# A change to a kernel

A Trainium2 kernel in raw Bass. Each change is traced through the code before it is run; then its result is given, and at the end why.

## The inputs

The reference program's inputs, by name, type and shape:

~~~text
x: float32 [8, 128, 256]
ctx_2048: float32 [8, 128, 256]
g_xattn: float32 [2]
g_ffn: float32 [2]
L0_xattn_ln_w: float32 [256]
L0_xattn_ln_b: float32 [256]
L0_xattn_wq: float32 [2048, 256]
L0_xattn_wq_scale: float32 []
L0_xattn_q_in_scale: float32 [256]
L0_xattn_wqx: float32 [2048, 256]
L0_xattn_wqx_scale: float32 []
L0_xattn_qx_in_scale: float32 [256]
L0_xattn_wk: float32 [1024, 256]
L0_xattn_wk_scale: float32 []
L0_xattn_k_in_scale: float32 [256]
L0_xattn_wv: float32 [1024, 256]
L0_xattn_wv_scale: float32 []
L0_xattn_v_in_scale: float32 [256]
L0_xattn_w_kv_x: float32 [2048, 256]
L0_xattn_qln_w: float32 [128]
L0_xattn_qln_b: float32 [128]
L0_xattn_kln_w: float32 [128]
L0_xattn_kln_b: float32 [128]
L0_xattn_qxln_w: float32 [128]
L0_xattn_qxln_b: float32 [128]
L0_xattn_kxln_w: float32 [128]
L0_xattn_kxln_b: float32 [128]
L0_xattn_wproj: float32 [256, 4096]
L0_xattn_proj_w_scale: float32 []
L0_xattn_proj_in_scale: float32 []
L0_xattn_proj_smooth: float32 [4096]
L0_ffn_Wg: float32 [8, 256]
L0_ffn_W1: float32 [8, 176, 256]
L0_ffn_W2: float32 [8, 176, 256]
L0_ffn_W3: float32 [8, 256, 176]
L1_xattn_WQ: float32 [128, 128]
L1_xattn_WK: float32 [128, 128]
L1_xattn_WV: float32 [128, 128]
L1_ffn_gate_weight: float32 [8, 256]
L1_ffn_wi: float32 [8, 256, 1024]
L1_ffn_wo: float32 [8, 1024, 256]
~~~

## The kernel

This version passes the check below. Parts that the changes do not touch are left out, as marked.

~~~python
import concourse.bass as bass
from concourse import mybir
from contextlib import ExitStack
F32 = mybir.dt.float32
F32R = mybir.dt.float32r
BF16 = mybir.dt.bfloat16
U16 = mybir.dt.uint16
U32 = mybir.dt.uint32
ALU = mybir.AluOpType
ACT = mybir.ActivationFunctionType
AX = mybir.AxisListType
P = 128
NB, DM = 8, 256
KD = DM // P
G, DH = 8, 128
EPS = 1e-5
CONSTS = (-0.5, EPS, 0.5, 1.0 / DH, 0.25, 0.5, 1.0 / DM, 0.25)
FP8_MAX = 448.0
PARAM_COLS = dict(ln_w=KD, ln_b=KD, in_scale=4 * KD, w_scale=4, q_w=1, q_b=1, k_w=1, k_b=1,
                  qx_w=1, qx_b=1, kx_w=1, kx_b=1, smooth=4 * G, g_xattn=2, g_ffn=2, proj_in=1, proj_w=1)
NPARAM = sum(PARAM_COLS.values())
E0, H0 = 8, 176
HID = E0 * H0
NJ = HID // P
TB = 512
NBLK, TPB = NB * P // TB, TB // P
E1, I1, CAP = 8, 1024, 160
NI = I1 // P
HALF = CAP // 2
TABLE_COLS = dict(mask=3 * P, iota_e=E1, tri=P)
NTABLE = sum(TABLE_COLS.values())
def flamingo(nc, x_in, ctxT_in, params_in, wqkv_in, wkvx_in, wproj_in, ident_in, w12_in, w3_in, wg_in, sel_in,
             table_in, ctx_in, wqkv1_in, gw_in, wiwo_in, out):
    es = ExitStack()
    with es:
        sems = {}
        def sem(name):
            return es.enter_context(nc.semaphore(name))
        def wait(eng, s, value):
            if isinstance(value, int) and value <= 0:
                return
            eng.wait_ge(s, value)
        top = [(nc.sbuf_base + 63) // 64 * 64]
        def place(name, shape, dt, at=None):
            size = 1
            for n in shape[1:]:
                size *= n
            size = (size * (2 if dt in (BF16, U16) else 4) + 31) // 32 * 32
            if at is None:
                at = top[0]
                top[0] += size
            return nc.alloc_sbuf_tensor_at(name, list(shape), dt, offset=at)
        X = place("X", [P, NB, DM], F32)
        ctx_at = top[0]
        CTXT = place("CTXT", [P, NB, KD, P], F32)
# ... lines 56 to 61 left out
        def param(name, j=None, n=1):
            a, b = col[name]
            return prm[:, a:b] if j is None else prm[:, a + j:a + j + n]
# ... lines 65 to 69 left out
        WH = place("WH", [P, G, KD, 768], F32R)
        WL = place("WL", [P, G, KD, 768], F32R)
        WX = place("WX", [P, G, KD, 256], F32)
        region1_end = slot_wp = top[0]
        WP = place("WP", [P, G, 4, DM], BF16)
# ... lines 75 to 77 left out
        QT = place("QT", [P, 2, 4, P], F32)
        KT = place("KT", [P, 2, 2, P], F32)
        V = place("V", [P, G, 2, DH], F32)
        prob = place("prob", [P, 2, 4, P], F32)
        PT = place("PT", [P, 2, 4, P], F32)
        stage = place("stage", [P, 3, 768], F32)
        XQ = place("XQ", [P, 4, KD, P], F32R)
        CT = place("CT", [P, KD, P], F32)
# ... lines 86 to 91 left out
        CAT = place("CAT", [P, 2, 4, P], BF16)
# ... lines 93 to 105 left out
        PS = es.enter_context(nc.psum_tensor("PS", [P, 8, 512], F32))
# ... lines 107 to 109 left out
        def over(name, shape, dt=F32):
            nonlocal at
            size = 1
            for n in shape[1:]:
                size *= n
            t = place(name, shape, dt, at=at)
            at += (size * (2 if dt in (BF16, U16) else 4) + 31) // 32 * 32
            return t
# ... lines 118 to 125 left out
        SLOT = 4 * (KD * I1 + NI * DM)
# ... lines 127 to 130 left out
        WI = [place(f"WI{e}", [P, KD, I1], F32, at=slots[e]) for e in range(E1)]
        WO = [place(f"WO{e}", [P, NI, DM], F32, at=slots[e] + 4 * KD * I1) for e in range(E1)]
        at = slot_rest + SLOT
        N = over("N", [P, NB, DM])
        NT = over("NT", [P, KD, NB * P])
        table = over("table", [P, NTABLE])
        tcol, n = {}, 0
# ... lines 138 to 140 left out
        WG = over("WG", [P, KD, E0])
        GW = over("GW", [P, KD, E1])
# ... lines 143 to 145 left out
        zeros = over("zeros", [P, DM])
# ... lines 147 to 154 left out
        tri = over("tri", [P, P], BF16)
        ones = over("ones", [P, P], BF16)
# ... lines 157 to 160 left out
        NTH = place("NTH", [P, KD, NB * P], F32R, at=slot_rest)
        NTL = place("NTL", [P, KD, NB * P], F32R, at=slot_rest + 4 * KD * NB * P)
        WTE = over("WTE", [16, NB * P], F32R)
        SEL = over("SEL", [16, HID], F32R)
        selraw_at = at
        sA = over("sA", [P, 2, TB])
        tB = over("tB", [P, 2, TB])
        HHH = over("HHH", [P, 2, TB], F32R)
        HHL = over("HHL", [P, 2, TB], F32R)
# ... lines 170 to 173 left out
        CTX = place("CTX", [P, NB, DM], F32, at=ctx_at)
        at = work_at
        assert 2 * KD * NB * P <= KD * I1 + NI * DM
        QK = over("QK", [P, 2, 2, DM])
        VT = over("VT", [P, 2, 2, P])
# ... lines 179 to 184 left out
        DT = over("DT", [P, 2, KD, CAP])
        ET = over("ET", [P, 2, KD, CAP])
        HM = over("HM", [P, NI, CAP])
        DIN = over("DIN", [P, E1, 2, DM])
        EO = place("EO", [HALF, 2, 2, DM], F32, at=ctx_at)
        assert at <= nc.sbuf_usable_end, at
        GR = place("GR", [P, NB, DM], F32, at=region2)
        ein = nc.dram_tensor("ein", [E1 * CAP, DM], F32, kind="Internal").ap()
        eout = nc.dram_tensor("eout", [E1 * CAP, DM], F32, kind="Internal").ap()
# ... lines 194 to 213 left out
        MARKS = ("sums", "diff", "d2", "scaled", "var", "eps", "rstd")
        h_marks, ln_marks = [[sem(f"{kind}_{m}") for m in MARKS] for kind in ("heads", "ln")]
        hstd, ln_rstd = h_marks[-1], ln_marks[-1]
        MEAN, RSTD = 4, 8
        norm5_done, nbias_done, negative_done = sem("norm5_done"), sem("nbias_done"), sem("negative_done")
        LATER = 2 * NB
# ... lines 220 to 224 left out
        Z = {n: sem(n) for n in names}
# ... lines 226 to 234 left out
        LAG_NORM, LAG_T, LAG_S, LAG_EXP, LAG_PT, LAG_O, LAG_ROUND, LAG_F = 1, 2, 3, 4, 5, 6, 7, 8
        def schedule(eng, step):
            for g in range(G):
                step(0, g, 0)
            with eng.Fori(1, NB - 1) as b:
                for g in range(G):
                    step(b, g, 1)
            for g in range(G):
                step(NB - 1, g, 2)
            for g in range(LAG_F):
                step(NB, g, 3)
        def unit(b, g, lag, kind):
            if kind == 0 and g < lag or kind == 3 and g >= lag:
                return None
            ub = b if g >= lag else b - 1
            return G * b + (g - lag), (g - lag) % G, ub
        LAG_SC, LAG_SM, LAG_VT, LAG_PV, LAG_N3, LAG_G3 = 1, 2, 3, 4, 5, 6
        def schedule1(step):
            for n in range(NB + LAG_G3):
                step(n, lambda lag, n=n: n - lag if 0 <= n - lag < NB else None)
        EARLY = NB - 1
        PARTS = [range(EARLY), range(EARLY, NB), range(TPB), range(TPB, NB)] + [range(b, b + 1) for b in range(NB)]
        BANKS = ((0, 3), (3, 3), (6, 2))
# ... lines 258 to 260 left out
        def _(sp):
# ... lines 262 to 277 left out
            def expert_weights(e):
                sp.dma_start(WI[e][:, :, :], wiwo_in[e, :, 0:KD * I1].rearrange("p (k i) -> p k i", k=KD))\
                    .then_inc(wiwo_in_s[e], 16)
                sp.dma_start(WO[e][:, :, :], wiwo_in[e, :, KD * I1:].rearrange("p (c o) -> p c o", c=NI))\
                    .then_inc(wiwo_in_s[e], 16)
# ... lines 283 to 286 left out
            sp.wait_ge(P_done, NB * G)
            sp.dma_start(WG[:, :, :], wg_in).then_inc(Z["wg_in_s"], 16)
            sp.dma_start(table[:, :], table_in).then_inc(Z["table_in_s"], 16)
            sp.dma_start(GW[:, :, :], gw_in).then_inc(Z["gw_in_s"], 16)
# ... lines 291 to 296 left out
            expert_weights(2)
            sp.wait_ge(Z["zeroed"], 1)
            for e in range(E1):
                for h in range(2):
                    at = CAP * e + HALF * h
                    sp.dma_start(ein[at:at + HALF], zeros[0:HALF, :]).then_inc(ein_zero, 16)
            sp.wait_ge(Z["w12h"], NJ)
            sp.wait_ge(Z["w12l"], NJ)
            expert_weights(3)
            sp.wait_ge(Z["y_done"], NBLK * NJ)
            for e in (0, 4, 5, 6):
                expert_weights(e)
# ... lines 309 to 323 left out
        def _(pool):
# ... lines 325 to 328 left out
            def mean_rstd(u, rows, stats, n, kind, ready, marks, negative=None, ready_at=None):
# ... lines 330 to 332 left out
                pool.wait_ge(ready, ready_at or u + 1)
                tt(rows(3, 1), stats(1, 1), stats(4, 1), ALU.subtract).then_inc(hdiff, 1)
                tt(rows(0, 2), stats(1, 2), stats(4, 2), ALU.add).then_inc(hsums, 1)
                pool.wait_ge(hdiff, u + 1)
                tt(rows(2, 1), rows(3, 1), rows(3, 1), ALU.mult).then_inc(hd2, 1)
                pool.wait_ge(hsums, u + 1)
                pool.wait_ge(hd2, u + 1)
                tt(rows(4, 3), rows(0, 3), const(2 + 3 * kind, 3), ALU.mult).then_inc(hscaled, 1)
                if negative is not None:
                    tt(negative, rows(0, 1)[:, 0, n - 1:n], consts[:, 0, 0:1], ALU.mult).then_inc(negative_done, 1)
                pool.wait_ge(hscaled, u + 1)
                tt(rows(7, 1), rows(5, 1), rows(6, 1), ALU.add).then_inc(hvar, 1)
                pool.wait_ge(hvar, u + 1)
                tt(rows(9, 1), rows(7, 1), const(1, 1), ALU.add).then_inc(heps, 1)
                pool.wait_ge(heps, u + 1)
                tt(rows(8, 1), rows(9, 1), const(0, 1), ALU.pow).then_inc(hrstd, 1)
            def heads(u, r):
                wait(pool, norm_done, u - 1)
                wait(pool, norm5_done, u - 1)
                mean_rstd(u, lambda i, m: sm[:, r, i:i + m], lambda i, m: st[:, r, :, i:i + m]
                          .rearrange("p n f -> p f n"), 6, 0, stats_done, h_marks, negative=nbias[:, r, 0:1])
                pool.wait_ge(hstd, u + 1)
                pool.wait_ge(negative_done, u + 1)
                nc.gpsimd.tensor_tensor(nbias[:, r, 1:2], nbias[:, r, 0:1], sm[:, r, RSTD, 5:6], ALU.mult)\
                    .then_inc(nbias_done, 1)
            def batch_rstd(c, j):
                mean_rstd(2 * c + j, lambda i, m: lsm[:, j, i:i + m].unsqueeze(2),
                          lambda i, m: lst[:, j, i:i + m].unsqueeze(2), 1, 1, ln_stats, ln_marks)
            def part_rstd(u):
                t0, t1 = PARTS[u][0], PARTS[u][-1] + 1
                mean_rstd(LATER + u, lambda i, m: sm8[:, i:i + m, t0:t1], lambda i, m: st8[:, t0:t1, i:i + m]
                          .rearrange("p n f -> p f n"), t1 - t0, 1, st_done, ln_marks,
                          ready_at=u + 1)
            batch_rstd(0, 0)
            batch_rstd(0, 1)
            def step(b, g, kind):
                if kind == 0 and g < 4:
                    nc.gpsimd.dma_start(WP[:, 2 * g:2 * g + 2], wproj_in[:, 2 * g:2 * g + 2]).then_inc(wp_in[g], 16)
                at = unit(b, g, LAG_NORM, kind)
                if at:
                    heads(at[0], at[1] % 2)
                if kind < 2 and g < 2:
                    batch_rstd(b + 1, g)
                if kind == 3 and g == 0:
                    part_rstd(0)
# ... lines 378 to 402 left out
        def _(act):
# ... lines 404 to 407 left out
            def split_high(n):
                g, k = divmod(n, KD)
                act.wait_ge(stage_in[n % 3], 16 * (n // 3 + 1))
                for t, (a, b) in enumerate(((0, 256), (256, 384), (384, 512), (512, 768))):
                    last = nc.scalar.activation(WH[:, g, k, a:b], stage[:, n % 3, a:b], ACT.Identity,
                                                scale=wsc[:, t * KD + k:t * KD + k + 1])
                last.then_inc(wh_done, 1)
            def evacuate_projection(u, g):
                wait(act, norm_done, u - 1)
                wait(act, norm5_done, u - 1)
                wait(act, O_done, u - 6)
                act.wait_ge(P_done, u + 1)
                nc.scalar.activation(raw[:, g % 2], pP[:, :, 0:384], ACT.Identity)
                nc.scalar.activation(V[:, g], pP[:, :, 384:512], ACT.Identity).then_inc(evP_done, 1)
            def exponentials(u, g):
                wait(act, PT_done, u - 1)
                act.wait_ge(max_done, u + 1)
                for j in range(4):
                    last = nc.scalar.activation(prob[:, g % 2, j], pS[:, j], ACT.Exp, bias=nmax[:, g % 2, j:j + 1],
                                                accum_out=psum_[:, g % 2, j:j + 1])
                last.then_inc(exp_done, 1)
            def evacuate_queries(u, g):
                wait(act, S_done, u - 1)
                act.wait_ge(T_done, u + 1)
                for j in range(2):
                    last = nc.scalar.activation(QT[:, g % 2, 2 * j:2 * j + 2].rearrange("p j s -> p (j s)"),
                                                pTq[:, 256 * j:256 * j + 256], ACT.Identity,
                                                scale=qaff[:, 2 * j:2 * j + 1], bias=qaff[:, 2 * j + 1:2 * j + 2])
                last.then_inc(evTq_done, 1)
            def evacuate_keys(u, g):
                wait(act, S_done, u - 1)
                for j, name in enumerate(("k", "kx")):
                    last = nc.scalar.activation(KT[:, g % 2, j], pTk[:, P * j:P * j + P], ACT.Identity,
                                                scale=param(name + "_w"), bias=param(name + "_b"))
                last.then_inc(evTk_done, 1)
            def normalise_last(u, g):
                wait(act, T_done, u - 1)
                act.wait_ge(nbias_done, u + 1)
                nc.scalar.activation(nrm[:, g % 2, 5], raw[:, g % 2, 1, 2 * DH:3 * DH], ACT.Identity,
                                     scale=sm[:, g % 2, RSTD, 5:6], bias=nbias[:, g % 2, 1:2]).then_inc(norm5_done, 1)
            def prep_lnT(c):
                wait(act, qi_y, c)
                for k in range(KD):
                    last = nc.scalar.activation(lnT[:, k], pTk[:, 256 + P * k:256 + P * k + P], ACT.Identity,
                                                scale=param("ln_w", k), bias=param("ln_b", k))
                last.then_inc(lnT_done, 1)
            def out_scale(u, g):
                wait(act, cat_done, u - 1)
                act.wait_ge(O_done, u + 1)
                for j in range(4):
                    last = nc.scalar.activation(cy[:, g % 2, P * j:P * j + P], pO[:, j], ACT.Identity,
                                                scale=rsm[:, 4 * g + j:4 * g + j + 1])
                last.then_inc(co_y, 1)
            def evacuate_probs(u, g):
                wait(act, O_done, u - 1)
                act.wait_ge(PT_done, u + 1)
                nc.scalar.activation(PT[:, g % 2], pPT[:, :, :], ACT.Identity).then_inc(evPT_done, 1)
            def tokens_transposed(u, dst, done):
                act.wait_ge(Z["n_T"], u + 1)
                for t0, t1 in ((0, TPB), (TPB, EARLY)) if u == 0 else ((EARLY, NB),):
                    src = PS[:, t0 // TPB:t0 // TPB + 3:2, P * (t0 % TPB):P * (t0 % TPB + t1 - t0)]
                    last = nc.scalar.activation(dst[:, :, P * t0:P * t1], src, ACT.Identity)
                last.then_inc(done, 1)
            def split_w12_high(j):
                c = slice(P * j, P * j + P)
                nc.scalar.activation(W12H[:, :, :, c], W12[:, :, :, c], ACT.Identity).then_inc(Z["w12h"], 1)
            def split_w3_high(j):
                nc.scalar.activation(W3H[:, j], W3[:, j], ACT.Identity).then_inc(Z["w3h"], 1)
            for n in range(KD):
# ... lines 477 to 481 left out
            def step(b, g, kind):
                if kind == 0 and g + 1 < G:
                    for k in range(KD):
                        split_high((g + 1) * KD + k)
# ... lines 486 to 494 left out
                if t:
                    evacuate_queries(t[0], t[1])
                    if kind < 2 and g == 3:
                        prep_lnT(b + 1)
                    evacuate_keys(t[0], t[1])
                hd = unit(b, g, LAG_NORM, kind)
                if hd:
                    normalise_last(hd[0], hd[1])
                if kind == 3 and g == 2:
                    tokens_transposed(0, NT, Z["nt_raw"])
            schedule(act, step)
            tokens_transposed(0, NTH, Z["nt_hi"])
            act.wait_ge(Z["w12_in_s"], 16 * KD)
            act.wait_ge(Z["w3_in_s"], 16)
            for j in range(4):
                split_w12_high(j)
                split_w3_high(j)
            tokens_transposed(1, NT, Z["nt_raw"])
            tokens_transposed(1, NTH, Z["nt_hi"])
            act.wait_ge(Z["gap_done"], 1)
            nc.scalar.activation(r8[:, 1], r8[:, 0], ACT.Exp).then_inc(Z["gap_exp"], 1)
            for j in range(4, NJ):
                split_w12_high(j)
                split_w3_high(j)
            act.wait_ge(Z["sel_done"], 1)
            for v in range(NBLK * NJ):
                act.wait_ge(Z["ab_done"], v + 1)
                if v >= 2:
                    act.wait_ge(Z["tb_done"], v - 1)
                nc.scalar.activation(sA[:, v % 2], PS[:, v % 2], ACT.Silu).then_inc(Z["silu_done"], 1)
                if v >= 2:
                    act.wait_ge(Z["y_done"], v - 1)
                act.wait_ge(Z["hh_raw"], v + 1)
                nc.scalar.activation(HHH[:, v % 2], tB[:, v % 2], ACT.Identity).then_inc(Z["hh_hi"], 1)
            def step1(n, live):
                b = live(LAG_SM)
                if b is not None:
                    q = b % 2
                    act.wait_ge(Z["nmax1"], b + 1)
                    nc.scalar.activation(pr[:, q, 0], pr[:, q, 0], ACT.Exp, bias=nm1[:, q, 0:1],
                                         accum_out=sm1[:, q, 0:1])
                    nc.scalar.activation(pr[:, q, 1:3], pr[:, q, 1:3], ACT.Exp, bias=nm1[:, q, 1:2],
                                         accum_out=sm1[:, q, 1:2]).then_inc(Z["exp1"], 1)
                b = live(LAG_G3)
                if b is not None:
                    act.wait_ge(Z["n_T"], b + 3)
                    nc.scalar.activation(NT[:, :, P * b:P * b + P],
                                         PS[:, 6, DM * (b % 2):DM * (b % 2) + DM].rearrange("p (k s) -> p k s", k=KD),
                                         ACT.Identity).then_inc(Z["nt_raw"], 1)
                b = live(LAG_VT)
                if b is not None:
                    wait(act, Z["pv1"], b - 1)
                    act.wait_ge(Z["t1_done"], b + 1)
# ... lines 548 to 561 left out
            def tokens_out(e):
                wait(act, Z["H_done"], 3 * (e - 1))
                act.wait_ge(Z["D_done"], e + 1)
                nc.scalar.activation(DT[:, e % 2], PS[:, 0, 0:KD * CAP].rearrange("p (k c) -> p k c", k=KD),
                                     ACT.Identity).then_inc(Z["dt_ev"], 1)
            def outputs_out(e):
                wait(act, Z["Y_done"], e - 1)
                act.wait_ge(Z["E_done"], e + 1)
                for m in range(KD):
                    last = nc.scalar.activation(ET[:, e % 2, m], PS[:, (4, 6)[m], 0:CAP], ACT.Identity)
                last.then_inc(Z["et_ev"], 1)
# ... lines 573 to 584 left out
        def _(dve):
# ... lines 586 to 599 left out
            def prep_stats(c):
                wait(dve, n1_done, c)
                dve.wait_ge(x_in_s[0 if isinstance(c, int) and c == 0 else 1], 16)
                nc.vector.bn_stats(lst[:, 0], X[:, c, :]).then_inc(ln_stats, 1)
            def prep_norm1(c):
                dve.wait_ge(ln_rstd, 2 * c + 1)
                nc.vector.tensor_scalar(n12[:, 0], X[:, c, :], lsm[:, 0, MEAN:MEAN + 1], lsm[:, 0, RSTD:RSTD + 1], ALU.subtract, ALU.mult)\
                    .then_inc(n1_done, 1)
                dve.wait_ge(n1_done, c + 1)
                nc.vector.bn_stats(lst[:, 1], n12[:, 0]).then_inc(ln_stats, 1)
            def prep_norm2(c):
                dve.wait_ge(ln_rstd, 2 * c + 2)
                nc.vector.tensor_scalar(n12[:, 1], n12[:, 0], lsm[:, 1, MEAN:MEAN + 1], lsm[:, 1, RSTD:RSTD + 1], ALU.subtract, ALU.mult)\
                    .then_inc(n2_done, 1)
            def clip(y, done):
                nc.vector.tensor_scalar(y, y, FP8_MAX, -FP8_MAX, ALU.min, ALU.max).then_inc(done, 1)
            def exponent(y, m, clip_done, done, n):
                dve.wait_ge(clip_done, n)
                nc.vector.tensor_scalar(m.bitcast(U16), y.bitcast(U16), 0x7F80, None, ALU.bitwise_and)\
                    .then_inc(done, 1)
            def magic(m, and_done, done, n):
                dve.wait_ge(and_done, n)
                nc.vector.tensor_scalar(m.bitcast(U16), m.bitcast(U16), float(0x3C80), float(0x0240), ALU.max, ALU.add)\
                    .then_inc(done, 1)
            def add_magic(y, m, m_done, done, n):
                dve.wait_ge(m_done, n)
                nc.vector.tensor_tensor(y, y, m, ALU.add).then_inc(done, 1)
            def prep_scale(c):
                dve.wait_ge(lnT_done, c + 1)
                dve.wait_ge(rsc_done, 1)
                nc.vector.tensor_tensor(qy[:, :].rearrange("p (t k s) -> p t k s", t=4, k=KD),
                                        lnT[:, :, :].unsqueeze(1).broadcast_to([P, 4, KD, P]),
                                        rsc[:, :].rearrange("p (t k) -> p t k", t=4).unsqueeze(3)
                                        .broadcast_to([P, 4, KD, P]), ALU.mult).then_inc(qi_y, 1)
            def prep_round(c):
                dve.wait_ge(qi_y, c + 1)
                clip(qy[:, :], qi_clip)
                exponent(qy[:, :], qm[:, :], qi_clip, qi_and, c + 1)
                magic(qm[:, :], qi_and, qi_m, c + 1)
                add_magic(qy[:, :], qm[:, :], qi_m, qi_t, c + 1)
            def prep_finish(c):
                wait(dve, P_done, G * c)
                dve.wait_ge(qi_t, c + 1)
                nc.vector.tensor_tensor(XQ[:, :, :, :].rearrange("p t k s -> p (t k s)"), qy[:, :], qm[:, :],
                                        ALU.subtract)
                dve.wait_ge(ctx_in_s[0 if isinstance(c, int) and c == 0 else 1], 16)
                nc.vector.tensor_copy(CT[:, :, :], CTXT[:, c]).then_inc(xq_done, 1)
            def split_low(n):
                g, k = divmod(n, KD)
                dve.wait_ge(wh_done, n + 1)
                for t, (a, b) in enumerate(((0, 256), (256, 384), (384, 512), (512, 768))):
                    last = nc.vector.scalar_tensor_tensor(WL[:, g, k, a:b], stage[:, n % 3, a:b],
                                                          wsc[:, t * KD + k:t * KD + k + 1],
                                                          WH[:, g, k, a:b].bitcast(F32), ALU.mult, ALU.subtract)
                last.then_inc(wl_done, 1)
            def maxima(u, g):
                wait(dve, exp_done, u - 1)
                dve.wait_ge(S_done, u + 1)
                nc.vector.tensor_reduce(nmax[:, g % 2], pS[:, :, :], AX.X, ALU.max, negate=True).then_inc(max_done, 1)
            def head_stats(u, g):
                wait(dve, hstd, u - 1)
                dve.wait_ge(evP_done, u + 1)
                for i in range(6):
                    last = nc.vector.bn_stats(st[:, g % 2, i], raw[:, g % 2, i // 3, (i % 3) * DH:(i % 3 + 1) * DH])
                last.then_inc(stats_done, 1)
            def head_norm(u, g):
                wait(dve, T_done, u - 1)
                dve.wait_ge(hstd, u + 1)
                for i in range(5):
                    last = nc.vector.tensor_scalar(nrm[:, g % 2, i], raw[:, g % 2, i // 3, (i % 3) * DH:(i % 3 + 1) * DH],
                                                   sm[:, g % 2, MEAN, i:i + 1], sm[:, g % 2, RSTD, i:i + 1],
                                                   ALU.subtract, ALU.mult)
                last.then_inc(norm_done, 1)
            def probs_norm(u, g):
                dve.wait_ge(rinv_done, u + 1)
                nc.vector.tensor_tensor(prob[:, g % 2], prob[:, g % 2],
                                        rinv[:, g % 2].unsqueeze(2).broadcast_to([P, 4, P]), ALU.mult)\
                    .then_inc(pn_done, 1)
            def out_finish(u, g):
                wait(dve, F_done, u - 1)
                dve.wait_ge(co_t, u + 1)
                nc.vector.tensor_tensor(CAT[:, g % 2].rearrange("p j s -> p (j s)"), cy[:, g % 2], cm[:, :],
                                        ALU.subtract).then_inc(cat_done, 1)
            def tile_stats(u, i):
                last = nc.vector.bn_stats(st8[:, i], X[:, i, :])
                if i == PARTS[u][-1]:
                    last.then_inc(st_done, 1)
            def tile_norms(u):
                dve.wait_ge(ln_rstd, LATER + u + 1)
                for i in PARTS[u]:
                    nc.vector.tensor_scalar(N[:, i], X[:, i, :], sm8[:, MEAN, i:i + 1], sm8[:, RSTD, i:i + 1],
                                            ALU.subtract, ALU.mult).then_inc(ln_done, 1)
            tt = nc.vector.tensor_tensor
            def tokens_low(u):
                t0, t1 = PARTS[u][0], PARTS[u][-1] + 1
                dve.wait_ge(Z["nt_raw"], u + 1)
                dve.wait_ge(Z["nt_hi"], u + 1)
                tt(NTL[:, :, P * t0:P * t1], NT[:, :, P * t0:P * t1], NTH[:, :, P * t0:P * t1].bitcast(F32),
                   ALU.subtract).then_inc(Z["nt_lo"], 1)
            prep_stats(0)
# ... lines 700 to 706 left out
            PREP = {0: prep_stats, 1: prep_norm1, 2: prep_norm2, 4: prep_scale, 6: prep_round}
            def step(b, g, kind):
                if kind in (1, 2) and g == 0:
                    prep_finish(b)
                mx, co, hd = (unit(b, g, lag, kind) for lag in (LAG_EXP, LAG_ROUND, LAG_NORM))
# ... lines 712 to 715 left out
                if co:
# ... lines 717 to 720 left out
                    magic(cm[:, :], co_and, co_m, n)
                if kind < 2 and g in PREP:
                    PREP[g](b + 1)
                if kind == 0 and g + 1 < G:
                    for k in range(KD):
                        split_low((g + 1) * KD + k)
# ... lines 727 to 735 left out
                if hd:
                    head_norm(hd[0], hd[1])
                if kind == 3 and g == 0:
                    for i in PARTS[0]:
                        dve.wait_ge(res_done, i + 2)
                        tile_stats(0, i)
                if kind == 3 and g == 1:
                    dve.wait_ge(P_done, G * NB)
                    tile_norms(0)
                f = unit(b, g, LAG_F, kind)
                if f and f[1] == G - 1:
                    dve.wait_ge(F_done, f[0] + 1)
                    dve.wait_ge(gate_done, 1)
# ... lines 749 to 752 left out
            def step_of(name):
                total[0] += 1
                counts[name] = total[0]
                return routing, 1
            def after(name):
                return routing, counts[name]
# ... lines 759 to 779 left out
            best(0)
            tt(r8[:, 0], mx8[:, :, 1], mx8[:, :, 0], ALU.subtract).then_inc(Z["gap_done"], 1)
            dve.wait_ge(Z["table_in_s"], 16)
            dve.wait_ge(*after("ixf_done"))
            for c in range(2):
                last = tt(oh8[:, c], over_tiles(tcol["iota_e"]), bc(ixf[:, :, c], [P, NB, 8]), ALU.is_equal)
            last.then_inc(*step_of("eq_done"))
            dve.wait_ge(Z["gap_exp"], 1)
            nc.vector.tensor_scalar(r8[:, 2], r8[:, 1], 1.0, None, ALU.add).then_inc(*step_of("gap_den"))
            dve.wait_ge(*after("gap_den"))
            nc.vector.reciprocal(r8[:, 3], r8[:, 2]).then_inc(*step_of("gap_p1"))
            dve.wait_ge(*after("gap_p1"))
            tt(r8[:, 4], r8[:, 3], r8[:, 1], ALU.mult).then_inc(*step_of("gap_p2"))
            dve.wait_ge(*after("gap_p2"))
            dve.wait_ge(*after("eq_done"))
            for c in range(2):
                last = tt(oh8[:, c], oh8[:, c], bc(r8[:, 3 + c], [P, NB, 8]), ALU.mult)
            last.then_inc(*step_of("eqw_done"))
            dve.wait_ge(*after("eqw_done"))
            tt(w8[:, :, :], oh8[:, 0], oh8[:, 1], ALU.add).then_inc(*step_of("w_done"))
            dve.wait_ge(*after("w_done"))
            nc.vector.tensor_copy(w8h[:, :, :], w8[:, :, :]).then_inc(*step_of("w_hi"))
            dve.wait_ge(*after("w_hi"))
            nc.vector.tensor_copy(w8p[:, :, 0], w8h[:, :, :].bitcast(F32))
            tt(w8p[:, :, 1], w8[:, :, :], w8h[:, :, :].bitcast(F32), ALU.subtract).then_inc(Z["w_parts"], 1)
            dve.wait_ge(Z["sel_in_s"], 16)
            nc.vector.tensor_copy(SEL[:, :], selraw[:, :]).then_inc(Z["sel_done"], 1)
            dve.wait_ge(Z["w_T"], 1)
            for h in range(2):
                last = nc.vector.tensor_copy(WTE[:, TB * h:TB * h + TB], PS[0:16, 5 + h])
            last.then_inc(Z["w_te"], 1)
            dve.wait_ge(gate_done, 1)
            def add_mixture(blk):
                dve.wait_ge(Z["y_done"], NJ * blk + NJ)
                for i in range(TPB):
                    xi = X[:, TPB * blk + i, :]
                    last = nc.vector.scalar_tensor_tensor(xi, PS[:, 6 + i // 2, DM * (i % 2):DM * (i % 2) + DM],
                                                          gate[:, 2:3], xi, ALU.mult, ALU.add)
                last.then_inc(Z["x2_done"], 1)
            def block_stats(blk):
                dve.wait_ge(Z["x2_done"], blk + 1)
                for i in range(TPB):
                    last = nc.vector.bn_stats(st8[:, TPB * blk + i], X[:, TPB * blk + i, :])
                last.then_inc(st_done, 1)
            nc.vector.tensor_copy(tri[:, :], tcol["tri"])
            nc.vector.memset(ones[:, :], 1.0).then_inc(Z["tri_done"], 1)
            nc.vector.memset(zeros[:, :], 0.0).then_inc(Z["zeroed"], 1)
            for v in range(NBLK * NJ):
                dve.wait_ge(Z["silu_done"], v + 1)
                if v >= 2:
                    dve.wait_ge(Z["hh_done"], v - 1)
                tt(tB[:, v % 2], sA[:, v % 2], PS[:, 2 + v % 2], ALU.mult).then_inc(Z["tb_done"], 1)
                dve.wait_ge(Z["tb_done"], v + 1)
                dve.wait_ge(Z["wt_done"], v + 1)
                tt(tB[:, v % 2], tB[:, v % 2], PS[:, 4 + v % 2], ALU.mult).then_inc(Z["hh_raw"], 1)
                if v == NJ:
                    add_mixture(0)
                if v >= 2:
                    dve.wait_ge(Z["y_done"], v - 1)
                dve.wait_ge(Z["hh_hi"], v + 1)
                tt(HHL[:, v % 2], tB[:, v % 2], HHH[:, v % 2].bitcast(F32), ALU.subtract)\
                    .then_inc(Z["hh_done"], 1)
                if v == NJ:
                    block_stats(0)
                if v == NJ + 2:
                    tile_norms(2)
            add_mixture(1)
            block_stats(1)
            def step1(n, live):
                if n == TPB - 1:
                    tile_norms(3)
                b = live(LAG_SM)
                if b is not None:
# ... lines 853 to 860 left out
                if b is not None:
                    q = b % 2
                    wait(dve, Z["t1_done"], b - 1)
                    dve.wait_ge(Z["s1_done"], b + 1)
                    tt(pr[:, q], PS[:, 2, 0:3 * P].rearrange("p (j s) -> p j s", j=3),
                       tcol["mask"].rearrange("p (j s) -> p j s", j=3), ALU.add).then_inc(Z["masked"], 1)
                    dve.wait_ge(Z["masked"], b + 1)
                    nc.vector.tensor_reduce(nm1[:, q, 0:1], pr[:, q, 0], AX.X, ALU.max, negate=True)
                    nc.vector.tensor_reduce(nm1[:, q, 1:2], pr[:, q, 1:3], AX.XY, ALU.max, negate=True)\
                        .then_inc(Z["nmax1"], 1)
                if live(LAG_N3) is not None and n < NB:
                    tile_norms(FIRST_N3 + live(LAG_N3))
                b = live(LAG_PV)
                if b is not None:
# ... lines 875 to 878 left out
                    tile_stats(FIRST_N3 + b, b)
                if live(LAG_N3) is not None and n >= NB:
                    tile_norms(FIRST_N3 + live(LAG_N3))
            schedule1(step1)
            best(1)
            dve.wait_ge(*after("ixf_done"))
            tt(oh8[:, 1], over_tiles(tcol["iota_e"]), bc(ixf[:, :, 0], [P, NB, 8]), ALU.is_equal)\
                .then_inc(*step_of("oh_done"))
            tt(oh8[:, 0], sc8[:, :, :], bc(mx8[:, :, 0], [P, NB, 8]), ALU.subtract).then_inc(Z["l_sub"], 1)
            dve.wait_ge(*after("oh_done"))
            nc.vector.tensor_copy(oh16[:, :, :], oh8[:, 1]).then_inc(Z["oh_b"], 1)
# ... lines 890 to 893 left out
            dve.wait_ge(Z["ranks_done"], 1)
            tt(w8[:, :, :], oh8[:, 1], PS[:, 5, 0:NB * 8].rearrange("p (i e) -> p i e", i=NB), ALU.mult)\
                .then_inc(*step_of("rk_mul"))
            dve.wait_ge(*after("rk_mul"))
# ... lines 898 to 903 left out
            dve.wait_ge(*after("rk_keep"))
            tt(r8[:, 5], r8[:, 4], r8[:, 3], ALU.mult).then_inc(*step_of("rk_a"))
            tt(r8[:, 6], r8[:, 1], r8[:, 3], ALU.mult).then_inc(*step_of("rk_b"))
            nc.vector.tensor_scalar(r8[:, 0], r8[:, 3], -float(E1 * CAP), float(E1 * CAP), ALU.mult, ALU.add)\
                .then_inc(*step_of("rk_out"))
# ... lines 909 to 911 left out
            dve.wait_ge(*after("rk_c"))
            tt(idx[:, 0], r8[:, 7], r8[:, 0], ALU.add)
            nc.vector.tensor_copy(idx[:, 1], r8[:, 7]).then_inc(Z["idx_done"], 1)
            nc.vector.tensor_scalar(r8[:, 2], r8[:, 6], gate[:, 3:4], None, ALU.mult).then_inc(*step_of("wgt_done"))
            def rows_out(e):
                wait(dve, eo_out[e % 2], 16 * (e // 2))
                dve.wait_ge(Z["Y_done"], e + 1)
                nc.vector.tensor_copy(EO[:, e % 2], PS[0:HALF, 5].rearrange("p (h o) -> p h o", h=2))\
                    .then_inc(Z["eo_ev"], 1)
# ... lines 921 to 923 left out
            for i in range(NB):
                dve.wait_ge(gathered[i], 32 if i < 4 or i >= NB - 2 else 16)
                nc.vector.scalar_tensor_tensor(X[:, i, :], GR[:, i, :], r8[:, 2, i:i + 1], X[:, i, :],
                                               ALU.mult, ALU.add).then_inc(Z["fin_done"], 1)
        @block.tensor
        def _(pe):
# ... lines 930 to 935 left out
            def project(u, g, b):
                if g == 0:
                    pe.wait_ge(xq_done, b + 1)
                wait(pe, evP_done, u)
                if isinstance(u, int) and u < G:
                    pe.wait_ge(wl_done, KD * (g + 1))
                    pe.wait_ge(wx_in[g], 16)
                for t, (bank, a, w0, w1) in enumerate(((0, 0, 0, 256), (0, 256, 256, 384), (0, 384, 384, 512),
                                                       (1, 0, 512, 768))):
                    for k in range(KD):
                        for W in (WL, WH):
                            mm(pP[:, bank, a:a + w1 - w0], XQ[:, t, k], W[:, g, k, w0:w1],
                               start=(k == 0 and W is WL), stop=(k == KD - 1 and W is WH))
                for k in range(KD):
                    last = mm(pP[:, 1, 256:512], CT[:, k], WX[:, g, k], start=(k == 0), stop=(k == KD - 1))
                last.then_inc(P_done, 1)
            def transpose_heads(u, g, b, kind, gs):
# ... lines 953 to 955 left out
                wait(pe, evTk_done, u)
                if kind < 2 and gs == 3:
                    pe.wait_ge(n2_done, b + 2)
                    wait(pe, lnT_done, b + 1)
# ... lines 960 to 967 left out
            def scores(u, g):
                pe.wait_ge(evTq_done, u + 1)
                pe.wait_ge(evTk_done, u + 1)
                wait(pe, exp_done, u)
                for j in range(4):
                    last = mm(pS[:, j], QT[:, g % 2, j], KT[:, g % 2, j // 2], start=True, stop=True)
                last.then_inc(S_done, 1)
            def transpose_probs(u, g):
                pe.wait_ge(pn_done, u + 1)
                wait(pe, evPT_done, u)
                for j in range(4):
                    last = nc.tensor.transpose(pPT[:, j], prob[:, g % 2, j], ident[:, :])
                last.then_inc(PT_done, 1)
            def values(u, g):
                pe.wait_ge(evPT_done, u + 1)
                wait(pe, co_y, u)
                for j in range(2):
                    last = mm(pO[:, 2 * j:2 * j + 2], V[:, g, j], PT[:, g % 2, 2 * j:2 * j + 2], start=True, stop=True)
                last.then_inc(O_done, 1)
            def output(u, g, b):
                pe.wait_ge(cat_done, u + 1)
                if g == 0:
                    pe.wait_ge(res_done, b + 1)
                pe.wait_ge(wp_in[g // 2], 16)
                for j in range(4):
                    last = mm(pF[:, 0:DM], CAT[:, g % 2, j], WP[:, g, j], start=(g == 0 and j == 0),
                              stop=(g == G - 1 and j == 3))
                last.then_inc(F_done, 1)
            def gate_scores(i, W):
                for k in range(KD):
                    last = mm(PS[:, 4, 8 * i:8 * i + 8], NT[:, k, P * i:P * i + P], W[:, k],
                              start=(k == 0), stop=(k == KD - 1))
                if i == NB - 1:
                    last.then_inc(Z["scores_done"], 1)
            def transpose_tokens(u):
                pe.wait_ge(ln_done, PARTS[u][-1] + 1)
                for k in range(KD):
                    for i in PARTS[u]:
                        at = P * (i % TPB)
                        last = nc.tensor.transpose(PS[:, 2 * k + i // TPB, at:at + P], N[:, i, P * k:P * k + P],
                                                   ident[:, :])
                last.then_inc(Z["n_T"], 1)
            def step(b, g, kind):
                f, o, t, pt, p, s = (unit(b, g, lag, kind) for lag in (LAG_F, LAG_O, LAG_T, LAG_PT, 0, LAG_S))
                if o:
                    values(o[0], o[1])
                if pt:
                    transpose_probs(pt[0], pt[1])
                if f:
                    output(*f)
                if p:
                    project(*p)
                if t:
                    transpose_heads(t[0], t[1], b, kind, g)
                if s:
                    scores(s[0], s[1])
                if kind == 3 and g == 2:
                    pe.wait_ge(evP_done, G * NB)
                    pe.wait_ge(evTq_done, G * NB)
                    pe.wait_ge(evTk_done, G * NB)
                    transpose_tokens(0)
                if kind == 3 and g >= 4:
                    pe.wait_ge(exp_done, G * NB)
                    pe.wait_ge(Z["nt_raw"], 1)
                    pe.wait_ge(Z["wg_in_s"], 16)
                    for i in PARTS[0][2 * (g - 4):2 * (g - 3)]:
                        gate_scores(i, WG)
            schedule(pe, step)
            transpose_tokens(1)
            pe.wait_ge(Z["nt_raw"], 2)
            gate_scores(EARLY, WG)
            def inputs(v, blk, j):
                pe.wait_ge(Z["w12l"], j + 1)
                if v >= 2:
                    pe.wait_ge(Z["tb_done"], v - 1)
                for which in range(2):
                    n = 0
                    for k in range(KD):
                        for W, NN in ((W12L, NTH), (W12H, NTL), (W12H, NTH)):
                            last = mm(PS[:, 2 * which + v % 2], W[:, k, which, P * j:P * j + P],
                                      NN[:, k, TB * blk:TB * blk + TB], start=(n == 0), stop=(n == 5))
                            n += 1
                last.then_inc(Z["ab_done"], 1)
            def weights(v, blk, j):
                if v >= 2:
                    pe.wait_ge(Z["hh_raw"], v - 1)
                mm(PS[:, 4 + v % 2], SEL[:, P * j:P * j + P], WTE[:, TB * blk:TB * blk + TB], start=True, stop=True)\
                    .then_inc(Z["wt_done"], 1)
            def mixed(v, j):
                pe.wait_ge(Z["hh_done"], v + 1)
                pe.wait_ge(Z["w3l"], j + 1)
                for i in range(TPB):
                    for n, (H, W) in enumerate(((HHH, W3L), (HHL, W3H), (HHH, W3H))):
                        last = mm(PS[:, 6 + i // 2, DM * (i % 2):DM * (i % 2) + DM], H[:, v % 2, P * i:P * i + P],
                                  W[:, j], start=(j == 0 and i % 2 == 0 and n == 0), stop=(j == NJ - 1 and n == 2),
                                  skip_group_check=True)
                last.then_inc(Z["y_done"], 1)
            def queries_keys(b):
                pe.wait_ge(ln_done, NB + b + 1)
                wait(pe, Z["qk_ev"], b)
                mm(PS[:, 0, 0:DM], WQ1[:, 0], N[:, b, :], start=True, stop=True)
                mm(PS[:, 0, DM:2 * DM], WQ1[:, 1], CTX[:, b], start=True, stop=True).then_inc(Z["qkv_done"], 1)
            pe.wait_ge(Z["nt_hi"], 2)
            pe.wait_ge(Z["nt_lo"], 2)
            for v in range(2):
                inputs(v, 0, v)
            pe.wait_ge(Z["w_parts"], 1)
            for i in range(NB):
                last = nc.tensor.transpose(PS[0:16, 5 + i // 4, P * (i % 4):P * (i % 4) + P],
                                           w8p[:, i].rearrange("p a e -> p (a e)"), ident[:, :])
            last.then_inc(Z["w_T"], 1)
            pe.wait_ge(Z["w_te"], 1)
            pe.wait_ge(Z["sel_done"], 1)
            for v in range(2):
                weights(v, 0, v)
            for v in range(NBLK * NJ):
                blk, j = divmod(v, NJ)
                if v + 2 < NBLK * NJ:
                    inputs(v + 2, (v + 2) // NJ, (v + 2) % NJ)
                    weights(v + 2, (v + 2) // NJ, (v + 2) % NJ)
                if j == 0 and blk:
                    pe.wait_ge(Z["x2_done"], blk)
                if v == NBLK * NJ - 1:
                    pe.wait_ge(Z["wqkv1_in_s"], 16)
                    pe.wait_ge(Z["ctx1_in_s"], 16)
                    pe.wait_ge(Z["tb_done"], v)
                    queries_keys(0)
                mixed(v, j)
            def step1(n, live):
                b = live(LAG_G3)
                if b is not None:
                    pe.wait_ge(ln_done, 2 * NB + b + 1)
                    pe.wait_ge(Z["nt_raw"], b + 2)
                    for k in range(KD):
                        at = DM * (b % 2) + P * k
                        last = nc.tensor.transpose(PS[:, 6, at:at + P], N[:, b, P * k:P * k + P], ident[:, :])
                    last.then_inc(Z["n_T"], 1)
                b = live(LAG_VT)
                if b is not None:
                    q = b % 2
# ... lines 1108 to 1135 left out
                if b is not None:
                    pe.wait_ge(Z["nt_raw"], b + 3)
                    gate_scores(b, GW)
            pe.wait_ge(Z["gw_in_s"], 16)
            schedule1(step1)
            pe.wait_ge(Z["oh_b"], 1)
            pe.wait_ge(Z["tri_done"], 1)
            flat = oh16[:, :, :].rearrange("p i e -> p (i e)")
            mm(PS[:, 5, 0:NB * 8], tri[:, :], flat, start=True, stop=False)
            for d in range(1, NB):
                last = mm(PS[:, 5, 8 * d:NB * 8], ones[:, :], flat[:, 0:8 * (NB - d)], start=False, stop=(d == NB - 1))
            last.then_inc(Z["ranks_done"], 1)
            def dispatch(e):
                pe.wait_ge(ein_in[min(e, 1)], 16 + 16)
                wait(pe, Z["dt_ev"], e)
                for k in range(KD):
                    for h in range(2):
                        at = CAP * k + HALF * h
                        last = nc.tensor.transpose(PS[:, 0, at:at + HALF], DIN[0:HALF, e, h, P * k:P * k + P],
                                                   ident[0:HALF, 0:HALF])
                last.then_inc(Z["D_done"], 1)
            def up(e):
                pe.wait_ge(Z["dt_ev"], e + 1)
                pe.wait_ge(wiwo_in_s[e], 16 + 32)
                for bank, (c0, n) in enumerate(BANKS):
                    wait(pe, Z["gelu_done"], 3 * (e - 1) + bank + 1)
                    for c in range(c0, c0 + n):
                        for k in range(KD):
                            last = mm(PS[:, 1 + bank, CAP * (c - c0):CAP * (c - c0) + CAP],
                                      WI[e][:, k, P * c:P * c + P], DT[:, e % 2, k],
                                      start=(k == 0), stop=(k == KD - 1))
                    last.then_inc(Z["H_done"], 1)
            def down(e):
                wait(pe, Z["et_ev"], e)
                for bank, (c0, n) in enumerate(BANKS):
                    pe.wait_ge(Z["gelu_done"], 3 * e + bank + 1)
                    for c in range(c0, c0 + n):
                        for m in range(KD):
                            last = mm(PS[:, (4, 6)[m], 0:CAP], WO[e][:, c, P * m:P * m + P], HM[:, c],
                                      start=(c == 0), stop=(c == NI - 1))
                last.then_inc(Z["E_done"], 1)
            def rows(e):
                pe.wait_ge(Z["et_ev"], e + 1)
                wait(pe, Z["eo_ev"], e)
                for h in range(2):
                    for m in range(KD):
                        last = nc.tensor.transpose(PS[0:HALF, 5, DM * h + P * m:DM * h + P * m + P],
                                                   ET[:, e % 2, m, HALF * h:HALF * h + HALF], ident[:, :])
                last.then_inc(Z["Y_done"], 1)
# ... lines 1185 to 1193 left out
_OUT = (NB, P, DM)
def kernel(**inputs):
    import numpy as np
    import concourse.bacc as bacc
    from concourse.bass_utils import run_bass_kernel_spmd as run
    a = {k: np.asarray(v) for k, v in inputs.items()}
    def cols(name, n):
        return a[name].reshape(n, P).T
    def same(v, n):
        return np.broadcast_to(v.reshape(1, n), (P, n))
    L = "L0_xattn_"
# ... lines 1205 to 1212 left out
    def by_group(w, n):
        return w.reshape(G, n, KD, P).transpose(3, 0, 2, 1)
# ... lines 1215 to 1242 left out
    aps = [nc.dram_tensor(k, v.shape, mybir.dt.from_np(v.dtype), kind="ExternalInput").ap() for k, v in ins.items()]
    out = nc.dram_tensor("out", _OUT, F32, kind="ExternalOutput").ap()
# ... lines 1245 to 1248 left out
~~~

## The check

Each version is built for the chip and then run in the instruction-level simulator with its race detector on. The run must end, and the outputs must be finite and agree with the reference within bounds. A version can fail by a data race, a semaphore race, a deadlock, NaN or inf, wrong values, a read of memory that it has not written, or a refusal by the build. The simulator fills memory that was never written with NaN and refuses most reads of bytes that still belong to an earlier tile.

## Change 1, to the kernel above

~~~diff
--- before.py
+++ after.py
@@ -513,7 +513,7 @@
             tokens_transposed(1, NTH, Z["nt_hi"])
             act.wait_ge(Z["gap_done"], 1)
             nc.scalar.activation(r8[:, 1], r8[:, 0], ACT.Exp).then_inc(Z["gap_exp"], 1)
-            for j in range(4, NJ):
+            for j in range(4, 6):
                 split_w12_high(j)
                 split_w3_high(j)
             act.wait_ge(Z["sel_done"], 1)
@@ -522,6 +522,10 @@
                 if v >= 2:
                     act.wait_ge(Z["tb_done"], v - 1)
                 nc.scalar.activation(sA[:, v % 2], PS[:, v % 2], ACT.Silu).then_inc(Z["silu_done"], 1)
+                if v < 2:
+                    for j in range(6, 9) if v == 0 else range(9, NJ):
+                        split_w12_high(j)
+                        split_w3_high(j)
                 if v >= 2:
                     act.wait_ge(Z["y_done"], v - 1)
                 act.wait_ge(Z["hh_raw"], v + 1)
@@ -804,6 +808,16 @@
             tt(w8p[:, :, 1], w8[:, :, :], w8h[:, :, :].bitcast(F32), ALU.subtract).then_inc(Z["w_parts"], 1)
             dve.wait_ge(Z["sel_in_s"], 16)
             nc.vector.tensor_copy(SEL[:, :], selraw[:, :]).then_inc(Z["sel_done"], 1)
+            def times_silu(v):
+                dve.wait_ge(Z["silu_done"], v + 1)
+                if v >= 2:
+                    dve.wait_ge(Z["hh_done"], v - 1)
+                tt(tB[:, v % 2], sA[:, v % 2], PS[:, 2 + v % 2], ALU.mult).then_inc(Z["tb_done"], 1)
+            nc.vector.tensor_copy(tri[:, :], tcol["tri"])
+            nc.vector.memset(ones[:, :], 1.0).then_inc(Z["tri_done"], 1)
+            nc.vector.memset(zeros[:, :], 0.0).then_inc(Z["zeroed"], 1)
+            times_silu(0)
+            times_silu(1)
             dve.wait_ge(Z["w_T"], 1)
             for h in range(2):
                 last = nc.vector.tensor_copy(WTE[:, TB * h:TB * h + TB], PS[0:16, 5 + h])
@@ -821,14 +835,9 @@
                 for i in range(TPB):
                     last = nc.vector.bn_stats(st8[:, TPB * blk + i], X[:, TPB * blk + i, :])
                 last.then_inc(st_done, 1)
-            nc.vector.tensor_copy(tri[:, :], tcol["tri"])
-            nc.vector.memset(ones[:, :], 1.0).then_inc(Z["tri_done"], 1)
-            nc.vector.memset(zeros[:, :], 0.0).then_inc(Z["zeroed"], 1)
             for v in range(NBLK * NJ):
-                dve.wait_ge(Z["silu_done"], v + 1)
                 if v >= 2:
-                    dve.wait_ge(Z["hh_done"], v - 1)
-                tt(tB[:, v % 2], sA[:, v % 2], PS[:, 2 + v % 2], ALU.mult).then_inc(Z["tb_done"], 1)
+                    times_silu(v)
                 dve.wait_ge(Z["tb_done"], v + 1)
                 dve.wait_ge(Z["wt_done"], v + 1)
                 tt(tB[:, v % 2], tB[:, v % 2], PS[:, 4 + v % 2], ALU.mult).then_inc(Z["hh_raw"], 1)
@@ -1026,14 +1035,16 @@
                     pe.wait_ge(evTq_done, G * NB)
                     pe.wait_ge(evTk_done, G * NB)
                     transpose_tokens(0)
-                if kind == 3 and g >= 4:
+                if kind == 3 and g in (5, 7):
                     pe.wait_ge(exp_done, G * NB)
                     pe.wait_ge(Z["nt_raw"], 1)
                     pe.wait_ge(Z["wg_in_s"], 16)
-                    for i in PARTS[0][2 * (g - 4):2 * (g - 3)]:
+                    for i in PARTS[0][0:2] if g == 5 else PARTS[0][2:5]:
                         gate_scores(i, WG)
             schedule(pe, step)
             transpose_tokens(1)
+            for i in PARTS[0][5:]:
+                gate_scores(i, WG)
             pe.wait_ge(Z["nt_raw"], 2)
             gate_scores(EARLY, WG)
             def inputs(v, blk, j):
@@ -1076,14 +1087,16 @@
                 last = nc.tensor.transpose(PS[0:16, 5 + i // 4, P * (i % 4):P * (i % 4) + P],
                                            w8p[:, i].rearrange("p a e -> p (a e)"), ident[:, :])
             last.then_inc(Z["w_T"], 1)
+            inputs(2, 0, 2)
             pe.wait_ge(Z["w_te"], 1)
             pe.wait_ge(Z["sel_done"], 1)
             for v in range(2):
                 weights(v, 0, v)
             for v in range(NBLK * NJ):
                 blk, j = divmod(v, NJ)
+                if v + 3 < NBLK * NJ:
+                    inputs(v + 3, (v + 3) // NJ, (v + 3) % NJ)
                 if v + 2 < NBLK * NJ:
-                    inputs(v + 2, (v + 2) // NJ, (v + 2) % NJ)
                     weights(v + 2, (v + 2) // NJ, (v + 2) % NJ)
                 if j == 0 and blk:
                     pe.wait_ge(Z["x2_done"], blk)
~~~

### Trace

1. Hunks in diff order.
   - ACT pre-loop: the W12/W3 high splits stop at j=5 (W12H, W3H; `w12h`, `w3h`).
   - ACT v loop: splits 6..8 go after silu 0 and splits 9..10 after silu 1.
   - DVE before the `w_T` wait: new `times_silu`; `tri`, `ones` and `zeros` writes moved up; `times_silu(0)` and `times_silu(1)` (sA, tB, banks 2 and 3; `silu_done`, `hh_done`, `tb_done`).
   - DVE v loop: the old writes are removed, and `times_silu(v)` runs only for v >= 2.
   - PE step tail: gate scores of tiles 0..1 at g=5 and 2..4 at g=7, with 5..6 after `transpose_tokens(1)` (bank 4, NT, `scores_done`).
   - PE mixture: `inputs(2, 0, 2)` before the `w_te` wait, and `inputs(v + 3, ...)` in the loop (banks 0..3; `w12l`, `tb_done`, `ab_done`).

2. High splits. NJ = 8*176/128 = 11. The pre-loop part gives j = 0..3 and then 4, 5; v=0 gives 6, 7, 8; v=1 gives 9, 10. All eleven appear once and in ascending order, so `w12h` and `w3h` still count to 11. The `w12_in_s` and `w3_in_s` waits stand before j=0 on the same queue. `inputs(v)` needs `w12l` >= j+1; the low splits' code is left out (within lines 378 to 402 or elsewhere), so only the count is judged. Do the first inputs need a split that follows a silu? `inputs(0)`, `inputs(1)` and `inputs(2)` need `w12l` 1, 2 and 3, which answer to j = 0..2, all before the loop. Nothing blocks there.

3. Gate scores. EARLY = 7, so `PARTS[0]` is 0..6. The slices give 0, 1; then 2, 3, 4; then 5, 6; then `gate_scores(EARLY, WG)` does tile 7. Each tile is scored once, and only i=7 increments `scores_done`. The waits `exp_done`, `nt_raw` >= 1 and `wg_in_s` run at g=5, ahead of tiles 0..6 on the same queue. Tiles 5 and 6 read NT columns 640 to 895, written by `tokens_transposed(0, NT, ...)`, which `nt_raw` >= 1 covers. Does `transpose_tokens(1)` in front of them touch bank 4? With i=7 it writes banks 2k+1, that is 1 and 3. It does not, and it waits only on `ln_done` >= 8, fed by DVE norms that do not depend on scores in the printed lines.

4. Moved DVE writes. `tri` reads `tcol["tri"]` after the earlier `table_in_s` wait on the same queue. `ones` and `zeros` are memsets into their `over` regions. `zeroed` now arrives earlier, and SP starts its zero DMAs sooner, with SP then waiting for `w12h` and `w12l` = NJ as before. Nothing in these lines waits on a later engine step.

5. `inputs(2, 0, 2)` on PE. It writes banks 0 and 2 after `tb_done` >= 1. `tb_done` = 1 follows `times_silu(0)`, which read bank 2 and waited for `silu_done` >= 1, so silu 0 had read bank 0. The write is ordered. For v=0 in the loop, `inputs(3)` waits `tb_done` >= 2 and writes banks 1 and 3, which `times_silu(1)` must have released. The same formula at a middle trip, v=10, gives `inputs(13)` waiting `tb_done` >= 12, the product of v=11. The last, at v=18, is `inputs(21)` waiting `tb_done` >= 20.

6. Does this run-ahead block itself? At PE v, `inputs(v+3)` needs `tb_done` >= v+2, so the product of v+1 must exist before `mixed(v)`. The DVE product for v+1 (v+1 >= 2) sits in DVE trip v+1, after DVE finishes trip v with `hh_done` = v+1. Trip v needs `wt_done` >= v+1, from `weights(v)`, issued at PE trip v-2. ACT must give silu v+1. In ACT trip v >= 2 it waits `y_done` >= v-1, met by `mixed(v-2)`, already issued before PE trip v. ACT trip v+1 issues silu v+1 before its own `y_done` wait. DVE trip v's own wait is `y_done` >= v-1, also met. So the steady part has no printed cycle.

7. The first trips on ACT and DVE together. How does silu 1 become available to `times_silu(1)`? The ACT queue is in program order:
   - v=0: wait `ab_done` >= 1; silu 0, giving `silu_done` = 1; splits 6, 7, 8; then `act.wait_ge(Z["hh_raw"], v + 1)`, that is `hh_raw` >= 1; then HHH 0.
   - v=1: wait `ab_done` >= 2; silu 1, giving `silu_done` = 2.

   So silu 1 is issued only once `hh_raw` has reached 1. The guard `if v >= 2` covers only the `y_done` wait; the `hh_raw` wait stands for v=0.

8. The DVE queue in program order:
   - `sel_done` increment, then the `tri`, `ones` and `zeros` writes;
   - `times_silu(0)`: `silu_done` >= 1 is met, and `tb_done` becomes 1;
   - `times_silu(1)`: `dve.wait_ge(Z["silu_done"], v + 1)` asks for 2;
   - after that the `w_T` wait, the WTE copies and the v loop, where trip 0 holds `tt(tB[:, v % 2], tB[:, v % 2], PS[:, 4 + v % 2], ALU.mult).then_inc(Z["hh_raw"], 1)`.

   The first `hh_raw` increment is therefore behind the wait for `silu_done` = 2, while `silu_done` = 2 is behind ACT's wait for `hh_raw` = 1. In the earlier version `times_silu` of v=1 stood after trip 0's `hh_raw` increment, so the wait could be met.

9. Could another line break the cycle? The printed increment of `silu_done` is the ACT silu alone, and that of `hh_raw` is the DVE product alone. ACT's `hh_raw` >= v+1 guards tB of exactly trip v, so the counts leave no room for a second incrementer. Both engines stop on their own waits; the Trainium skill states that ScalarE and VectorE are strict FIFO, so silu 1 cannot pass the blocked HHH 0. PE then halts too: `inputs(2)` passes with `tb_done` = 1, and `w_te` never comes because the WTE copies are behind the DVE wait.

10. Weighing. The gate score regrouping, moved memsets, split order and bank reuse show no fault in the printed lines. The circular wait of steps 7 and 8 depends on no timing and is met on every schedule, at the first mixture trip. The skill's page on hangs lists an unsatisfiable set of semaphore waits as a cause of a kernel hang. The forecast is that ACT stops at `hh_raw` >= 1 and DVE at `silu_done` >= 2, and the run does not end.

Verdict before the run: it deadlocks (chance of passing: 2 in 100).

### Result

The version deadlocked.

~~~text
DeadlockException: Deadlock detected!
simulate(): machine quiescent with 22 timeline(s) still parked — deadlock:
  core 0 I-2068: parked on SemWait { wait: SyncWait { sync_type: semaphore, id: 203, ant_name: Some("hh_raw"), wait_mode: sem_ge_imm, wait_value: Some(1), wait_reg: None }, receive_overhead_ns: 8 }
  core 0 I-248: parked on SemWait { wait: SyncWait { sync_type: semaphore, id: 188, ant_name: Some("w12h"), wait_mode: sem_ge_imm, wait_value: Some(11), wait_reg: None }, receive_overhead_ns: 0 }
  core 0 I-3521: parked on SemWait { wait: SyncWait { sync_type: semaphore, id: 207, ant_name: Some("silu_done"), wait_mode: sem_ge_imm, wait_value: Some(2), wait_reg: None }, receive_overhead_ns: 7 }
[cut]
~~~

## Trying a fix

Steps 7 and 8 found it: I-2068 is ACT at `hh_raw` 1, I-3521 is DVE at `silu_done` 2, I-248 is SP at `w12h` 11; the rest is cut. Silu 1 must precede the first `hh_raw` wait; moving it keeps DVE's early `times_silu(1)`.

~~~diff
--- before.py
+++ after.py
@@ -518,14 +518,17 @@
                 split_w3_high(j)
             act.wait_ge(Z["sel_done"], 1)
-            for v in range(NBLK * NJ):
+            def silu(v):
                 act.wait_ge(Z["ab_done"], v + 1)
                 if v >= 2:
                     act.wait_ge(Z["tb_done"], v - 1)
                 nc.scalar.activation(sA[:, v % 2], PS[:, v % 2], ACT.Silu).then_inc(Z["silu_done"], 1)
-                if v < 2:
-                    for j in range(6, 9) if v == 0 else range(9, NJ):
-                        split_w12_high(j)
-                        split_w3_high(j)
+            for v in range(2):
+                silu(v)
+                for j in range(6, 9) if v == 0 else range(9, NJ):
+                    split_w12_high(j)
+                    split_w3_high(j)
+            for v in range(NBLK * NJ):
                 if v >= 2:
+                    silu(v)
                     act.wait_ge(Z["y_done"], v - 1)
                 act.wait_ge(Z["hh_raw"], v + 1)
~~~

Silu 1 now waits only for `ab_done` 2, which PE reaches before `w_T`, and it fills the separate half `sA[:, 1]`. Every silu still runs once in order, and all eleven splits keep their order. `tb_done` can reach 2 before the WTE copies, which the bank waits allow. The remaining risk is a fault that the deadlock hid, likely in omitted lines around the moved memsets or scores; success is more likely. Chance of passing: 86 in 100.

The patched version passed the check.

The run confirms that the circular wait is gone and that no hidden fault showed in the simulator; the patched version was not run on a chip. The patch cures the fault and keeps VectorE's early products. It gives up one order: HHH 0 now stands behind silu 1 and splits 9 and 10. By the printed waits, moving `times_silu(1)` behind trip 0's product would also break the cycle; that version was not run. The moved memsets and regrouped scores passed together and were not tested alone.

## Why change 1 failed

Two in-order queues must not each hold, behind its own wait, the increment that the other waits for. The rule comes from the code's waits and from the Trainium skill's statement that ScalarE and VectorE are strict FIFO. Before the change, VectorE issued trip 0's product ahead of its wait for silu 1. A chip would hang as well, since no timing can meet such waits. Not run on a chip.

The trace in hindsight. The forecast of the trace was right: steps 7 and 8 decided it by setting the two queues side by side, and step 9 correctly excludes a second incrementer.

Step 6 tests the steady part, v >= 2, and leaves the first trips to step 7.

The counts hold: splits 4 to 5, 6 to 8 and 9 to 10 after 0 to 3 make eleven; the gate scores cover tiles 0 to 7 once; `inputs(21)` waits for `tb_done` 20. Step 2 rested partly on left-out low splits, which it said. The patched version keeps the lines of steps 3 to 5 and passes, which supports those steps in the simulator only.

To carry over. When a change hoists the first trips of a loop on one engine, check that the engine feeding them can also issue those trips without first waiting for a result that the hoisted code now precedes.
